# A change to a kernel

A Trainium2 kernel in raw Bass. Each change is traced through the code before it is run; then its result is given, and at the end why.

## The inputs

From the reference program:

~~~python
kernel_name = 'mk_conv_preact_d2_conv_nchw32_r4_a6f6dc'
_drawn_inputs = setup_inputs
def setup_inputs(seed: int=0):
    np.random.seed(seed)
    _w = jnp.asarray
    def _rec_inputs():
        import jax
        import jax.numpy as jnp
        _gk = jax.random.key(seed)
        x = -0.0003482 + 1 * jax.random.normal(jax.random.fold_in(_gk, 1), (16, 32, 48, 48), jnp.float32)
        return x
    x = _rec_inputs()
    def _L0_conv_setup():
        import jax, jax.numpy as jnp
        import numpy as np
        K = 9
        PAD = 4
        N_OUT, C_IN = (32, 32)
        def _gaussian_kernels(weight, k):
            sx, sy = (weight[..., 0], weight[..., 1])
            rad = weight[..., 2] / 180.0 * jnp.pi
            c, s = (jnp.cos(rad), jnp.sin(rad))
            sx2, sy2 = (sx * sx, sy * sy)
            a = c * c * sx2 + s * s * sy2
            b = c * s * (sx2 - sy2)
            d = s * s * sx2 + c * c * sy2
            det = a * d - b * b
            ia, ib, id_ = (d / det, -b / det, a / det)
            ax = jnp.arange(k, dtype=jnp.float32) - k // 2
            xx = ax[None, :]
            yy = ax[:, None]
            q = ia[..., None, None] * (xx * xx) + 2.0 * ib[..., None, None] * (xx * yy) + id_[..., None, None] * (yy * yy)
            ker = jnp.exp(-0.5 * q)
            return ker / jnp.sum(ker, axis=(-2, -1), keepdims=True)
        key = jax.random.key(seed)
        k1, k2, k3, k4, k5 = jax.random.split(key, 5)
        x = jax.random.normal(k1, (16, C_IN, 48, 48), jnp.float32)
        sx = jax.random.uniform(k2, (N_OUT, C_IN), jnp.float32, 0.2, 4.0)
        sy = jax.random.uniform(k3, (N_OUT, C_IN), jnp.float32, 0.2, 4.0)
        th = jax.random.uniform(k4, (N_OUT, C_IN), jnp.float32, 0.0, 2.0 * np.pi)
        weight = jnp.stack([sx, sy, th], axis=-1)
        bias = jax.random.normal(k5, (N_OUT,), jnp.float32) * 0.01
        return {'x': x, 'weight': weight, 'bias': bias}
    _L0_conv_all = _L0_conv_setup()
    _L0_conv_in = {k: v for k, v in _L0_conv_all.items() if k in ('weight', 'bias')}
    del _L0_conv_all
    def _L1_conv_setup():
        import jax, jax.numpy as jnp
        import numpy as np
        key = jax.random.key(seed)
        k1, k2 = jax.random.split(key)
        x = jax.random.normal(k1, (8, 32, 63, 63), dtype=jnp.float32)
        weight = jax.random.normal(k2, (32, 32, 5, 5), dtype=jnp.float32)
        return {'x': x, 'weight': weight}
    _L1_conv_all = _L1_conv_setup()
    _L1_conv_in = {k: v for k, v in _L1_conv_all.items() if k in ('weight',)}
    del _L1_conv_all
    return {'x': x, 'L0_conv_weight': _L0_conv_in['weight'], 'L0_conv_bias': _L0_conv_in['bias'], 'L1_conv_weight': _L1_conv_in['weight']}
def setup_inputs(seed=0):
    import zlib
    import numpy as np
    out = dict(_drawn_inputs(seed))
    spreads = {}
    factors = {'L0_conv_bias': 8.0}
    for name, (base, spread) in spreads.items():
        noise = np.random.default_rng([zlib.crc32(name.encode()), seed]).standard_normal(out[name].shape)
        drawn = base * np.exp(spread * noise) if base else spread * noise
        out[name] = jnp.asarray(drawn.astype(out[name].dtype))
    for name, factor in factors.items():
        out[name] = (out[name] * factor).astype(out[name].dtype)
    return out
~~~

## The kernel

This version passes the check below. Parts that the changes do not touch are left out, as marked.

~~~python
from contextlib import ExitStack
import numpy as np
import concourse.bass as bass
from concourse import mybir
ALU = mybir.AluOpType
ACT = mybir.ActivationFunctionType
AX_X, AX_XY = mybir.AxisListType.X, mybir.AxisListType.XY
F32 = mybir.dt.float32
F16 = mybir.dt.float16
BF16 = mybir.dt.bfloat16
I32 = mybir.dt.int32
P = 128
B, C, H, W = 16, 32, 48, 48
RB = P // C
T = H // RB
IMG = 2
NP = B // IMG
NQ = NP // 2
QI = 2 * IMG
# ... lines 20 to 24 left out
PAD1 = 4
G1 = 3
GROUP_ORDER = (1, 0, 2)
KB1, KB2 = 3, 2
NE = KB1 * RB
NW2 = KB2 * RB
OUTN = 384
# ... lines 32 to 41 left out
OWN = (1, 2, 0, 3, 4)
# ... lines 43 to 50 left out
OUT_FACTORS = (1 / 2, -1 / 2, 1.0, -1.0)
NF = len(OUT_FACTORS)
EPS = 1e-5
ROUND = 12582912.0
ROOT_BITS = float(0x5F3759DF + 6 * 2**23)
TWO_PI = 6.2831850
SMALL = 9
JUNK = C * KB2 * RB * K2 // 2
# ... lines 59 to 65 stand in the diff
    yy = (RB * (e // RB) - e % RB + kr - PAD1).astype(np.float32)
    mask = np.where(np.abs(yy) <= PAD1, 0.0, -1e30).astype(np.float32)
# ... lines 68 to 74 stand in the diff
            return ctx.enter_context(nc.sbuf_tensor(name, shape, dt))
        def sem(name):
            return ctx.enter_context(nc.semaphore(name))
        X = sb("X", [P, NP * PAIR])
# ... lines 79 to 93 left out
        mb = {c: sb(f"mb{c}", [P, OUTN]) for c in (1, 2)}
        ps = {c: sb(f"ps{c}", [P, OUTN]) for c in (1, 2)}
        pd = {c: sb(f"pd{c}", [P, OUTN]) for c in (1, 2)}
        bias_c = {c: sb(f"bias{c}", [P, 1]) for c in (1, 2)}
        warm = sb("warm", [P, 1])
        junk = sb("junk", [P, 2, JUNK], BF16)
        sums = {c: sb(f"sums{c}", [P, 2 * QI]) for c in (1, 2)}
# ... lines 101 to 110 stand in the diff
        rnd = sb("rnd", [P, 2, C])
        rnd2 = sb("rnd2", [P, 2, C])
        frac = sb("frac", [P, 2, C])
        sc = sb("sc", [P, 2, C])
        scq = rnd
        wq = sb("wq", [P, 2, C])
# ... lines 117 to 128 stand in the diff
        stage = sb("stage", [P, C, NW2 * K2])
        g2t = sb("g2t", [P, 4, K2, P])
# ... lines 131 to 136 left out
        banks = ctx.enter_context(nc.psum_tensor("banks", [P, 8, 512], F32))
# ... lines 138 to 140 left out
        x_loaded = [sem(f"x_loaded{n}") for n in range(NP)]
        tab_loaded = sem("tab_loaded")
        prm_loaded = sem("prm_loaded")
        bias_loaded = sem("bias_loaded")
        stage_loaded = sem("stage_loaded")
        z_loaded = [sem(f"z_loaded{b}") for b in range(2)]
        stored = sem("stored")
        pads_zero = sem("pads_zero")
        consts_set = sem("consts_set")
        ones_set = sem("ones_set")
        weights_added = sem("weights_added")
        plain_sums = sem("plain_sums")
        sums_done = {c: sem(f"sums{c}_done") for c in (1, 2)}
        stat_mm = sem("stat_mm")
        stat_read = sem("stat_read")
        small = {c: sem(f"small{c}") for c in (1, 2)}
        first_step_done = sem("first_step_done")
        std_done = {c: sem(f"std{c}_done") for c in (1, 2)}
        norm_done = {c: sem(f"norm{c}_done") for c in (1, 2)}
        parts_done = sem("parts_done")
        s_done = {c: sem(f"s{c}_done") for c in (1, 2)}
        turning = sem("turning")
        turned = {(i, part): sem(f"turned{i}{part}") for i in MIRROR for part in ("h", "l")}
        hi_done = {c: sem(f"hi{c}_done") for c in (1, 2)}
        lo_done = {c: sem(f"lo{c}_done") for c in (1, 2)}
        conv_mm = {c: sem(f"conv{c}_mm") for c in (1, 2)}
        m_read = {c: sem(f"m_read{c}") for c in (1, 2)}
# ... lines 168 to 174 stand in the diff
        wl1_done = sem("wl1_done")
        sums2_ready = sem("sums2_ready")
        ends2_ready = sem("ends2_ready")
        wh2_done = sem("wh2_done")
        wl2_done = sem("wl2_done")
# ... lines 180 to 211 left out
        def slot(j):
            return work[:, SLOT[j] * K1 * P:(SLOT[j] + 1) * K1 * P].rearrange("p (k e) -> p k e", k=K1)
        def weight1(i):
            return block1(0) if i == 0 else slot(i)
        def per_output(v, n):
            return v[:, :].unsqueeze(1).to_broadcast([P, n, C])
        def per_row(v):
# ... lines 219 to 224 stand in the diff
            return stage[:, :, :].rearrange("p o (e j) -> p j e o", j=K2)[:, :, e0:e0 + RB, :]
        def w2_at(i):
# ... lines 227 to 229 left out
        PADDED2 = ((1, 1 + W, 1, 0, W, 1), (0, W2, W2 - 1, 1, 3, 1), (W + 1, W + 3, 1, W - 2, W - 4, -1))
# ... lines 231 to 235 left out
        MARK = {}
        @block.sync
        def _(sp):
            def load(n):
                sp.dma_start(pair(n), dram_pair(x, n)).then_inc(x_loaded[n], 16)
            def shift(n):
                zf, src = Z[n % 2], pair(n)
                sp.wait_ge(out_done[1], 20 * (n // 2 + 1))
                wait(sp, norm_done[2], IMG * (n - 1))
                done = z_loaded[n % 2]
                sp.dma_start(zf[C:P, 0:PAIR], src[0:P - C, :]).then_inc(done, 16)
                sp.dma_start(zf[0:C, ROW:ROW + PAIR], src[P - C:P, :]).then_inc(done, 16)
# ... lines 248 to 252 left out
            def turn(at, i, part, w):
                sp.wait_ge(turning, at + 1)
                for k in range(RB):
                    sp.dma_start(w[1][(RB - 1 - k) * C:(RB - k) * C, i, :],
                                 turn_at[k * C:(k + 1) * C, at % 4, :]).then_inc(turned[i, part], 16)
# ... lines 258 to 267 stand in the diff
                turn(2 * at, i, "h", wh)
                turn(2 * at + 1, i, "l", wl)
            for qd in range(NQ):
# ... lines 271 to 276 left out
            sp.wait_ge(out_done[2], 5 * NP - 1)
            sp.dma_start(tile_rows(dram_pair(out, NP - 1))[:, :, 0:2 * ROW], tile_rows(pair(NP - 1))[:, :, 0:2 * ROW]).then_inc(stored, 16)
            sp.wait_ge(stored, 16 * (NP + 1))
        @block.vector
        def _(dve):
            count = [0]
            def done(ins):
                count[0] += 1
                ins.then_inc(dve_w, 1)
            def stage_end():
                dve.wait_ge(dve_w, count[0])
            tt, ts, stt = nc.vector.tensor_tensor, nc.vector.tensor_scalar, nc.vector.scalar_tensor_tensor
            def angles():
                dve.wait_ge(prm_loaded, 16)
                done(ts(turn[:, 0, :], prm[:, :, 2], 1.0 / 360.0, None, ALU.mult))
                done(ts(turn[:, 1, :], prm[:, :, 2], 1.0 / 360.0, 0.25, ALU.mult, ALU.add))
                stage_end()
                done(ts(rnd[:, :, :], turn[:, :, :], ROUND, None, ALU.add))
                stage_end()
                done(ts(rnd2[:, :, :], rnd[:, :, :], -ROUND, None, ALU.add))
                stage_end()
                done(tt(frac[:, :, :], turn[:, :, :], rnd2[:, :, :], ALU.subtract))
# ... lines 299 to 355 stand in the diff
                dve.wait_ge(exp_done, at + 1)
                at = slice(3 * g, 3 * g + 3)
                done(tt(slot(2)[:, at, :], block1(0)[:, at, :], block1(2)[:, at, :], ALU.add))
# ... lines 359 to 371 stand in the diff
                done(nc.vector.reciprocal(krec[:, :], ksum[:, :]))
                MARK["krec"] = count[0]
            def kernel_scale():
                dve.wait_ge(dve_w, MARK["krec"])
                done(ts(rs[:, :], krec[:, :], W_SCALE, None, ALU.mult))
                MARK["scale1"] = count[0]
# ... lines 378 to 381 left out
            def scaled(v, key, first=0, taps=K1):
                at = slice(first, first + taps)
                dve.wait_ge(dve_w, MARK["scale1"])
# ... lines 385 to 389 left out
            def low_kernel(k):
                i = OWN[k]
                for at, g in enumerate(GROUP_ORDER if k == 0 else (0,)):
                    dve.wait_ge(wh1_done, at + 1 if k == 0 else G1 + k)
                    at = slice(3 * g, 3 * g + 3) if k == 0 else slice(0, K1)
                    tt(wl[1][:, i, :].rearrange("p (k e) -> p k e", k=K1)[:, at, :], weight1(i)[:, at, :],
                       wh[1][:, i, :].rearrange("p (k e) -> p k e", k=K1)[:, at, :], ALU.subtract).then_inc(wl1_done, 1)
# ... lines 397 to 400 left out
            def layer2_scale():
                dve.wait_ge(stat_mm, READS.index("mean") + 1)
                ts(wclamp[:, :], WMEAN, 1e-30, None, ALU.max).then_inc(stat_read, 1)
# ... lines 404 to 412 left out
            def low_layer2():
                dve.wait_ge(sums2_ready, 2)
                dve.wait_ge(ends2_ready, 2)
                for k, i in enumerate(S2):
                    dve.wait_ge(wh2_done, k + 1)
                    stt(wl[2][:, i, :], flat2(g2t[:, i, :, :]), wsc[:, 0:1], wh[2][:, i, :], ALU.mult,
                        ALU.subtract).then_inc(wl2_done, 1)
            def first_stats():
# ... lines 421 to 437 left out
                stt(gof[1][:, :], mean, -1.0, rcp[1][:, :], ALU.mult, ALU.mult).then_inc(small[1], 1)
            def small_stats(c, n):
# ... lines 440 to 446 left out
                stt(msq[c][:, :], mean, -1.0, mean, ALU.mult, ALU.mult).then_inc(small[c], 2)
# ... lines 448 to 450 left out
                ts(vare[c][:, :], var[c][:, :], 0.0, EPS, ALU.max, ALU.add).then_inc(small[c], 1)
# ... lines 452 to 454 left out
                stt(msq[c][:, :], vare[c][:, :], -0.5 / (X_SCALE * X_SCALE), rcp[c][:, :], ALU.mult, ALU.mult).then_inc(small[c], 1)
# ... lines 456 to 458 left out
                stt(gsc[c][:, :], var[c][:, :], 1.5, rcp[c][:, :], ALU.add, ALU.mult).then_inc(small[c], 1)
                dve.wait_ge(small[c], at + 8)
                stt(gof[c][:, :], mean, -1.0, gsc[c][:, :], ALU.mult, ALU.mult).then_inc(small[c], 1)
# ... lines 462 to 476 left out
            def stream1(qd, i):
                wait(dve, hi_done[1], 8 * qd)
                wait(dve, lo_done[1], 8 * qd)
                if i in (1, 2):
                    parts_at(qd, 2)
                    ins = tt(s1_at(i), even("U"), odd("U"), ALU.add if i == 1 else ALU.subtract)
                elif i == 0:
                    parts_at(qd, 5)
                    ins = stt(s1_at(0), even("A"), -5.25, s1_at(0), ALU.mult, ALU.add)
                elif i == 7:
                    parts_at(qd, 6)
                    ins = stt(s1_at(7), odd("B"), -5.25, s1_at(7), ALU.mult, ALU.add)
                elif i in (3, 4):
                    parts_at(qd, 7)
                    ins = stt(s1_at(i), even("U"), 0.5, odd("U"), ALU.mult, ALU.add if i == 3 else ALU.subtract)
                else:
                    parts_at(qd, 8)
                    ins = stt(s1_at(i), odd("A"), 0.5 if i == 5 else -0.5, even("A"), ALU.mult, ALU.add)
                ins.then_inc(s_done[1], 1)
            def ends1(qd):
                wait(dve, hi_done[1], 8 * qd)
                wait(dve, lo_done[1], 8 * qd)
                part(tt(s1_at(0), d1(0), d1(6), ALU.subtract))
                part(tt(s1_at(7), d1(7), d1(1), ALU.subtract))
            def wide1(qd):
                parts_at(qd, 4)
                dve.wait_ge(s_done[1], 8 * qd + 2)
                part(stt(part_two("U"), part_two("B"), 4.0, part_two("A"), ALU.mult, ALU.add))
                dve.wait_ge(s_done[1], 8 * qd + 3)
                parts_at(qd, 7)
                part(stt(part_two("A"), part_two("A"), 4.0, part_two("B"), ALU.mult, ALU.add))
            def low_half(c, n, k):
# ... lines 509 to 512 left out
                tt(lo[c][:, i, :], src, hi[c][:, i, :], ALU.subtract).then_inc(lo_done[c], 1)
            def streams2(n):
                dve.wait_ge(norm_done[2], IMG * (n + 1))
                wait(dve, hi_done[2], 4 * n)
                wait(dve, lo_done[2], 4 * n)
                tt(tiled2(s32_2[:, 1, :]), d2(n, 1), d2(n, 2), ALU.add).then_inc(s_done[2], 1)
                tt(tiled2(s32_2[:, 2, :]), d2(n, 2), d2(n, 1), ALU.subtract).then_inc(s_done[2], 1)
                tt(tiled2(s32_2[:, 0, :]), d2(n, 0), d2(n, 2), ALU.subtract).then_inc(s_done[2], 1)
                tt(tiled2(s32_2[:, 3, :]), d2(n, 1), d2(n, 3), ALU.subtract).then_inc(s_done[2], 1)
# ... lines 522 to 528 stand in the diff
                dve.wait_ge(m_read[1], 3 * qd + g + 1)
                wait(dve, out_done[1], 20 * qd + (0, 6, 14)[g])
                stt(ps[1][:, :], product1(k), f, mb[1][:, :], ALU.mult, ALU.add).then_inc(mid_done[1], 1)
                stt(pd[1][:, :], product1(k), -f, mb[1][:, :], ALU.mult, ALU.add).then_inc(mid_done[1], 1)
            def rows1(qd, g):
                for which, src, factors in ((0, ps, EVEN_ROWS), (1, pd, ODD_ROWS)):
                    dve.wait_ge(mid_done[1], 6 * qd + 2 * g + which + 1)
                    for i in range(3):
                        k = 2 * i + which
                        if g > 0:
                            dve.wait_ge(out_done[1], 20 * qd + 8 if g == 1 else 20 * qd + 8 + 3 * which + i + 1)
                        stt(out1(qd, k), tiled1(src[1][:, :]), factors[g][i], out1(qd, k), ALU.mult, ALU.add).then_inc(out_done[1], 1)
            def end1(qd, k):
                row = 0 if k == 2 else M1 - 1
                dve.wait_ge(conv_mm[1], 8 * qd + k + 1)
                dve.wait_ge(out_done[1], 20 * qd + 6)
                stt(out1(qd, row), tiled1(product1(k)), UNIT, out1(qd, row), ALU.mult, ALU.add).then_inc(out_done[1], 1)
            def middle2(n):
                dve.wait_ge(conv_mm[2], 4 * n + 2)
                dve.wait_ge(m_read[2], n + 1)
                wait(dve, out_done[2], 5 * n)
                stt(ps[2][:, :], product2(n, 1), osc2[:, 0:1], mb[2][:, :], ALU.mult, ALU.add).then_inc(mid_done[2], 1)
                stt(pd[2][:, :], product2(n, 1), osc2[:, 1:2], mb[2][:, :], ALU.mult, ALU.add).then_inc(mid_done[2], 1)
            def rows2(n):
                for k, (src, m) in enumerate(((ps, 1), (pd, 2), (ps, 1))):
                    dve.wait_ge(mid_done[2], 2 * n + m)
                    tt(out2(n, k), out2(n, k), tiled2(src[2][:, :]), ALU.add).then_inc(out_done[2], 1)
            def end2(n, k):
                row = 0 if k == 2 else M2 - 1
                dve.wait_ge(conv_mm[2], 4 * n + k + 1)
                dve.wait_ge(out_done[2], 5 * n + (1 if k == 2 else 3))
                stt(out2(n, row), tiled2(product2(n, k)), osc2[:, k:k + 1], out2(n, row), ALU.mult, ALU.add).then_inc(out_done[2], 1)
            def last_plain_sum(i):
                dve.wait_ge(out_done[1], 20 * NQ)
                dve.wait_ge(stat_mm, READS.index((2, NQ - 2)) + 1)
                nc.vector.tensor_reduce(sums[2][:, i:i + 1], image(2 * NQ - 2 + i // IMG, i % IMG), AX_XY, ALU.add).then_inc(plain_sums, 1)
            def streams1_near(qd):
                outer_sum1(qd)
                inner1(qd)
                near1(qd)
# ... lines 569 to 578 stand in the diff
            def low_halves(c, n, ks):
                for k in ks:
                    low_half(c, n, k)
            def first_quad():
# ... lines 583 to 595 stand in the diff
                inner1(0)
                kernel_scale()
                stream1(0, 1)
                scaled(slot(1), ("weights1", 1), 3, 3)
                scaled(slot(1), ("weights1", 0), 0, 3)
                block_sums(2, 2)
                dve.wait_ge(dve_w, MARK["blocks", 2])
# ... lines 603 to 607 left out
                dve.wait_ge(dve_w, MARK["block1"])
# ... lines 609 to 621 left out
                dve.wait_ge(dve_w, MARK["block2"])
# ... lines 623 to 630 left out
                dve.wait_ge(dve_w, MARK["weights", 3])
# ... lines 632 to 657 left out
            def second_quad():
# ... lines 659 to 670 left out
                rows1(1, 1)
                streams2(1)
                low_halves(2, 1, range(2))
                middle1(1, 2)
                rows1(1, 2)
                low_halves(2, 1, range(2, 4))
# ... lines 677 to 739 stand in the diff
                    last_plain_sum(i)
                middle2(n)
                rows2(n)
                low_halves(2, n + 1, range(2))
                end2(n, 2)
                low_halves(2, n + 1, range(2, 4))
# ... lines 746 to 755 left out
                middle2(n + 2)
                rows2(n + 2)
                low_halves(2, n + 3, range(2))
                end2(n + 2, 2)
                low_halves(2, n + 3, range(2, 4))
                end2(n + 2, 3)
# ... lines 762 to 774 stand in the diff
                if qd > 0:
                    act.wait_ge(stat_mm, READS.index((c, qd - 1)) + 1)
                waste = junk[:, c - 1, 0:T * W].rearrange("p (t x) -> p t x", t=T)
                kinds = ((1, ACT.Square),) if shared else ((0, ACT.Identity), (1, ACT.Square))
                count = len(kinds) * images[0]
                for i in images:
                    n, m = 2 * qd + i // IMG, i % IMG
                    if c == 1:
                        act.wait_ge(x_loaded[n], 16)
                    for kind, function in kinds:
                        wait(act, sums_done[c], 2 * QI * qd + count)
                        col = QI * kind + i
                        nc.scalar.activation(waste, image(n, m), function,
                                             accum_out=sums[c][:, col:col + 1]).then_inc(sums_done[c], 1)
                        count += 1
            def standard_deviation(c, qd):
                act.wait_ge(small[c], SMALL * qd + 4)
                nc.scalar.activation(std[c][:, :], vare[c][:, :], ACT.Sqrt,
                                     scale=1.0 / (X_SCALE * X_SCALE)).then_inc(std_done[c], 1)
            def normalise1(qd, images=range(QI)):
                act.wait_ge(small[1], SMALL * (qd + 1))
                wait(act, s_done[1], 8 * qd)
                act.wait_ge(pads_zero, 2)
                for i in images:
                    h, m = i // IMG, i % IMG
                    for t in range(TILES1):
                        dst = P1[:, TILES1 * h + t, :].rearrange("p (r m x) -> p r m x", m=IMG, x=W)[:, 1 - t:ROWS1 - t, m, :]
                        src = image(2 * qd + h, m)[:, (M1 - 1) * t:(M1 - 1) * t + ROWS1 - 1, :]
                        ins = nc.scalar.activation(dst, src, ACT.Identity, bias=gof[1][:, i:i + 1], scale=gsc[1][:, i:i + 1])
                    ins.then_inc(norm_done[1], 1)
            def normalise2(n):
                qd = n // 2
                act.wait_ge(small[2], SMALL * (qd + 1))
                act.wait_ge(z_loaded[n % 2], ZDMA * 16 * (n // 2 + 1))
                wait(act, s_done[2], 4 * (n - 1))
                for m in range(IMG):
                    i = (n % 2) * IMG + m
                    src = Z[n % 2].rearrange("p (t m x) -> p t m x", m=IMG, x=W)[:, :, m, :]
                    dst = P2[n % 2].rearrange("p (t m x) -> p t m x", m=IMG, x=W2)[:, :, m, :]
                    for d0, d1_, ds_, s0, s1, ss in PADDED2:
                        ins = nc.scalar.activation(dst[:, :, d0:d1_:ds_], src[:, :, s0:s1:ss], ACT.Identity,
                                                   bias=gof[2][:, i:i + 1], scale=gsc[2][:, i:i + 1])
                    ins.then_inc(norm_done[2], 1)
# ... lines 818 to 824 left out
            def high_halves(c, n, ks):
                for k in ks:
                    high_half(c, n, k)
            def read_m1(qd, g):
                k = (0, 4, 6)[g]
                act.wait_ge(conv_mm[1], 8 * qd + k + 1)
                wait(act, mid_done[1], 6 * qd + 2 * g)
                src = banks[:, BANKS1[k], 0:OUTN]
                nc.scalar.activation(mb[1][:, :], src, ACT.Identity, bias=bias_c[1 if g == 0 else 2][:, 0:1],
                                     scale=FIRST1[g]).then_inc(m_read[1], 1)
# ... lines 835 to 845 stand in the diff
                dst = wh[1][:, i, :].rearrange("p (k e) -> p k e", k=K1)
                if k == 0:
                    for g in groups:
                        act.wait_ge(dve_w, MARK["weights1", g])
                        at = slice(3 * g, 3 * g + 3)
                        nc.scalar.copy(dst[:, at, :], weight1(i)[:, at, :]).then_inc(wh1_done, 1)
                else:
                    act.wait_ge(dve_w, MARK["weights", i])
                    nc.scalar.copy(dst, weight1(i)).then_inc(wh1_done, 1)
            def turn_kernel(at, i, part):
                own = MIRROR[i]
                count = G1 + OWN.index(own)
                act.wait_ge(wh1_done if part is wh else wl1_done, count)
# ... lines 859 to 873 left out
            def high_layer2():
                act.wait_ge(dve_w, MARK["scale2"])
                act.wait_ge(sums2_ready, 2)
                act.wait_ge(ends2_ready, 2)
                for i in S2:
                    nc.scalar.mul(wh[2][:, i, :], flat2(g2t[:, i, :, :]), wsc[:, 0:1]).then_inc(wh2_done, 1)
            act.wait_ge(dve_w, MARK["angle"])
# ... lines 881 to 899 left out
            act.wait_ge(bias_loaded, 16)
# ... lines 901 to 934 left out
            high_halves(2, 1, range(2))
            normalise1(2, range(2, 4))
            high_halves(2, 1, range(2, 4))
            channel_sums(1, 3)
            read_m2(1)
            high_halves(1, 2, range(2))
# ... lines 941 to 972 stand in the diff
            channel_sums(2, NQ - 1, range(2), shared=True)
            high_halves(2, n + 1, range(2, 3))
            channel_sums(2, NQ - 1, range(2, 4), shared=True)
            high_halves(2, n + 1, range(3, 4))
            standard_deviation(2, NQ - 1)
            read_m2(n + 1)
# ... lines 979 to 987 left out
        def _(pool):
            for h in range(2):
                nc.gpsimd.memset(P1[:, TILES1 * h, 0:ROW], 0.0)
# ... lines 991 to 1002 stand in the diff
                at = READS.index(key)
                if at > 0:
                    pe.wait_ge(first_step_done, 1)
                wait(pe, stat_read, at - 1)
            def stats(c, qd):
                shared = c == 2 and qd == NQ - 1
# ... lines 1009 to 1018 left out
            def conv1(qd, k):
                i = S1[k]
                dst = banks[:, BANKS1[k], 0:OUTN].rearrange("p (r x) -> p r x", x=W)
# ... lines 1022 to 1024 left out
                first = (1, 0, 2)
                for part, (wbuf, xbuf) in enumerate(((wh, hi), (wh, lo), (wl, hi))):
# ... lines 1027 to 1030 left out
                    for at, t in enumerate(taps):
                        if qd == 0 and part != 1 and at == 0 and i in MIRROR:
                            pe.wait_ge(turned[i, "h" if part == 0 else "l"], 16 * RB)
                        elif qd == 0 and part != 1 and (at % 3 == 0 if k == 0 else at == 0):
                            done = wh1_done if part == 0 else wl1_done
                            pe.wait_ge(done, at // G1 + 1 if k == 0 else G1 + OWN.index(i))
                        dx = t - PAD1
                        o0, o1 = max(0, -dx), W - max(0, dx)
                        src = xbuf[1][:, i, :].rearrange("p (r x) -> p r x", x=W)
                        ins = nc.tensor.matmul(dst[:, :, o0:o1], wbuf[1][:, i, t * P:(t + 1) * P], src[:, :, o0 + dx:o1 + dx],
                                               start=(part == 0 and at == 0), stop=(part == 2 and at == K1 - 1))
# ... lines 1042 to 1048 stand in the diff
                    if part == 1:
                        pe.wait_ge(lo_done[2], 4 * n + k + 1)
                    src = xbuf[2][:, i, :].rearrange("p (r x) -> p r x", x=W2)
# ... lines 1052 to 1063 left out
            def layer1(qd, k):
                bank = BANKS1[k]
                if bank in held:
                    pe.wait_ge(*held[bank])
# ... lines 1068 to 1074 stand in the diff
                    pe.wait_ge(wh2_done, k + 1)
                    pe.wait_ge(wl2_done, k + 1)
                conv2(n, k)
                held[bank] = READ2[k](n)
            pe.wait_ge(tab_loaded, 16)
# ... lines 1080 to 1112 left out
def kernel(x, L0_conv_weight, L0_conv_bias, L1_conv_weight):
# ... lines 1114 to 1120 left out
    arrays = {
        "x": np.ascontiguousarray(np.asarray(x).reshape(NP, IMG, C, T, RB, W).transpose(4, 2, 0, 3, 1, 5).reshape(P, NP * PAIR)),
        "w0": np.ascontiguousarray(np.tile(np.asarray(L0_conv_weight).transpose(1, 0, 2), (RB, 1, 1))),
        "bias": np.ascontiguousarray(np.tile(np.asarray(L0_conv_bias), RB).reshape(P, 1)),
# ... lines 1125 to 1134 left out
~~~

## The check

Each version is built for the chip and then run in the instruction-level simulator with its race detector on. The run must end, and the outputs must be finite and agree with the reference within bounds. A version can fail by a data race, a semaphore race, a deadlock, NaN or inf, wrong values, a read of memory that it has not written, or a refusal by the build. The simulator fills memory that was never written with NaN and refuses most reads of bytes that still belong to an earlier tile.

## Change 1, to the kernel above

~~~diff
--- before.py
+++ after.py
@@ -59,7 +59,7 @@
 WARMING = 13
 ZDMA = 6
 BANKS1 = (0, 1, 2, 3, 4, 0, 1, 5)
-BANKS2 = ((6, 2, 3, 0), (1, 4, 5, 6))
+BANKS2 = ((6, 2, 3, 0), (1, 4, 5, 6)) * 3 + ((2, 3, 0, 1), (4, 5, 6, 2))
 def table_constants():
     kr = np.arange(P)[:, None] // C
     e = np.arange(NE)[None, :]
@@ -68,7 +68,8 @@
     grp = (np.arange(P) % C) // (C // GROUPS)
     gm = (grp[:, None] == grp[None, :]).astype(np.float32) / np.float32(N_GROUP)
     fac = np.tile(np.array(OUT_FACTORS) / (X_SCALE * W_SCALE), (P, 1))
-    return np.concatenate([yy, yy * yy, mask, gm, fac], axis=1).astype(np.float32)
+    squares = np.tile(np.arange(1, PAD1 + 1) ** 2, (P, 1))
+    return np.concatenate([yy, yy * yy, mask, gm, fac, squares], axis=1).astype(np.float32)
 def build(nc, x, w0, bias, w1, tables, out):
     with ExitStack() as ctx:
         def sb(name, shape, dt=F32):
@@ -101,10 +102,11 @@
         mom = {c: sb(f"mom{c}", [P, 2, QI]) for c in (1, 2)}
         msq, var, vare, std, rcp, gsc, gof = ({c: sb(f"{k}{c}", [P, QI]) for c in (1, 2)}
                                               for k in ("msq", "var", "vare", "std", "rcp", "gsc", "gof"))
-        tab = sb("tab", [P, 3 * NE + P + NF])
+        tab = sb("tab", [P, 3 * NE + P + NF + PAD1])
         yy_t, yy2_t, mask_t = (tab[:, i * NE:(i + 1) * NE] for i in range(3))
         group_t = tab[:, 3 * NE:3 * NE + P]
-        factor_t = tab[:, 3 * NE + P:]
+        factor_t = tab[:, 3 * NE + P:3 * NE + P + NF]
+        squares_t = tab[:, 3 * NE + P + NF:]
         osc2 = sb("osc2", [P, NF])
         prm = sb("prm", [P, C, 3])
         turn = sb("turn", [P, 2, C])
@@ -117,12 +119,9 @@
         q = sb("q", [P, 16, C])
         bt = s32_1[:, 4, :].rearrange("p (e o) -> p e o", o=C)
         ca = s32_1[:, 0:4, :]
-        def ca_rows(k):
-            return ca[:, k - 1, :].rearrange("p (e o) -> p e o", o=C)
-        ak = sb("ak", [P, 4, C])
+        ak = sb("ak", [P, PAD1, C])
         arg = sb("arg", [P, K1, NE * C])
         ker = arg
-        ksg = sb("ksg", [P, G1, C])
         ksum = sb("ksum", [P, C])
         krec = sb("krec", [P, C])
         rs = sb("rs", [P, C])
@@ -168,7 +167,6 @@
         mid_done = {c: sem(f"mid{c}_done") for c in (1, 2)}
         out_done = {c: sem(f"out{c}_done") for c in (1, 2)}
         dve_w = sem("dve_w")
-        exponents_pool = sem("exponents_pool")
         sin_done = sem("sin_done")
         exp_done = sem("exp_done")
         wh1_done = sem("wh1_done")
@@ -219,6 +217,7 @@
             return v.unsqueeze(2).to_broadcast([P, NE, C])
         def per_chan(v):
             return v.unsqueeze(1).to_broadcast([P, NE, C])
+        twice = slot(4)[:, 0:G1, :]
         centre = arg[:, PAD1, :].rearrange("p (e o) -> p e o", o=C)
         def block2(b):
             e0 = (KB2 - 1 - b) * RB
@@ -258,10 +257,10 @@
             def store(n):
                 sp.wait_ge(out_done[2], 5 * (n + 1))
                 sp.dma_start(dram_pair(out, n), pair(n)).then_inc(stored, 16)
+            sp.dma_start(prm[:, :, :], w0).then_inc(prm_loaded, 16)
             load(0)
             load(1)
             sp.dma_start(stage[:, :, :], w1).then_inc(stage_loaded, 16)
-            sp.dma_start(bias_c[1][:, :], bias).then_inc(bias_loaded, 16)
             for n in range(2, NP):
                 load(n)
             for at, i in enumerate(MIRROR):
@@ -299,57 +298,51 @@
                 MARK["angle"] = count[0]
             def covariance():
                 mul = ALU.mult
-                done(tt(wq[:, 0, :], prm[:, :, 0], prm[:, :, 0], mul))
-                done(tt(wq[:, 1, :], prm[:, :, 1], prm[:, :, 1], mul))
+                done(tt(wq[:, :, :], prm[:, :, 0:2].rearrange("p o a -> p a o"), prm[:, :, 0:2].rearrange("p o a -> p a o"), mul))
+                stage_end()
+                done(tt(q[:, 5, :], wq[:, 0, :], wq[:, 1, :], ALU.subtract))
                 dve.wait_ge(sin_done, 1)
                 done(tt(scq[:, :, :], sc[:, :, :], sc[:, :, :], mul))
                 done(tt(q[:, 0, :], sc[:, 0, :], sc[:, 1, :], mul))
                 stage_end()
-                done(tt(q[:, 1, :], scq[:, 1, :], wq[:, 0, :], mul))
-                done(tt(q[:, 2, :], scq[:, 0, :], wq[:, 1, :], mul))
-                done(tt(q[:, 3, :], scq[:, 0, :], wq[:, 0, :], mul))
-                done(tt(q[:, 4, :], scq[:, 1, :], wq[:, 1, :], mul))
-                done(tt(q[:, 5, :], wq[:, 0, :], wq[:, 1, :], ALU.subtract))
-                stage_end()
-                done(tt(q[:, 6, :], q[:, 1, :], q[:, 2, :], ALU.add))
-                done(tt(q[:, 7, :], q[:, 3, :], q[:, 4, :], ALU.add))
+                done(tt(q[:, 1:5, :].rearrange("p (a b) o -> p a b o", a=2), wq[:, :, :].unsqueeze(2).to_broadcast([P, 2, 2, C]),
+                        scq[:, :, :].unsqueeze(1).to_broadcast([P, 2, 2, C]), mul))
                 done(tt(q[:, 8, :], q[:, 0, :], q[:, 5, :], mul))
                 stage_end()
+                done(tt(q[:, 6:8, :], q[:, 2:0:-1, :], q[:, 3:5, :], ALU.add))
+                done(tt(q[:, 10, :], q[:, 8, :], q[:, 8, :], mul))
+                stage_end()
                 done(tt(q[:, 9, :], q[:, 6, :], q[:, 7, :], mul))
-                done(tt(q[:, 10, :], q[:, 8, :], q[:, 8, :], mul))
                 stage_end()
                 done(tt(q[:, 11, :], q[:, 9, :], q[:, 10, :], ALU.subtract))
                 stage_end()
                 done(nc.vector.reciprocal(q[:, 12, :], q[:, 11, :]))
                 stage_end()
-                done(stt(q[:, 13, :], q[:, 7, :], -0.5, q[:, 12, :], mul, mul))
-                done(tt(q[:, 14, :], q[:, 8, :], q[:, 12, :], mul))
-                done(stt(q[:, 15, :], q[:, 6, :], -0.5, q[:, 12, :], mul, mul))
-                stage_end()
-                MARK["quadratic"] = count[0]
+                done(stt(q[:, 13:15, :], q[:, 6:8, :], -0.5, q[:, 12, :].unsqueeze(1).to_broadcast([P, 2, C]), mul, mul))
+                done(tt(q[:, 15, :], q[:, 8, :], q[:, 12, :], mul))
+                stage_end()
             def exponent_parts():
                 mul = ALU.mult
                 dve.wait_ge(tab_loaded, 16)
-                done(tt(centre, per_row(yy2_t), per_chan(q[:, 15, :]), mul))
-                for k in range(1, 5):
-                    done(ts(ak[:, k - 1, :], q[:, 13, :], float(k * k), None, mul))
+                done(tt(centre, per_row(yy2_t), per_chan(q[:, 13, :]), mul))
+                done(tt(ak[:, :, :], squares_t.unsqueeze(2).to_broadcast([P, PAD1, C]),
+                        q[:, 14, :].unsqueeze(1).to_broadcast([P, PAD1, C]), mul))
                 stage_end()
                 done(tt(centre, centre, per_row(mask_t), ALU.add))
-                stage_end()
-                MARK["centre"] = count[0]
-                for k in (3, 2, 1):
-                    done(tt(ca_rows(k), centre, per_chan(ak[:, k - 1, :]), ALU.add))
-                    MARK["offset", k] = count[0]
+                done(tt(bt[:, :, :], per_row(yy_t), per_chan(q[:, 15, :]), mul))
+                stage_end()
+            def offsets(first, last):
+                n = last - first + 1
+                at = slice(first - 1, last)
+                done(tt(ca[:, at, :].rearrange("p k (e o) -> p k e o", o=C), centre.unsqueeze(1).to_broadcast([P, n, NE, C]),
+                        ak[:, at, :].unsqueeze(2).to_broadcast([P, n, NE, C]), ALU.add))
+                MARK["offsets"] = count[0]
+                stage_end()
             def exponents(g):
                 btf = bt[:, :, :].rearrange("p e o -> p (e o)")
                 for t in range(3 * g, 3 * g + 3):
                     k = t - PAD1
                     if k != 0:
-                        if abs(k) == PAD1:
-                            dve.wait_ge(exponents_pool, 2)
-                        else:
-                            dve.wait_ge(exponents_pool, 1)
-                            dve.wait_ge(dve_w, MARK["offset", abs(k)])
                         done(stt(arg[:, t, :], btf, float(k), ca[:, abs(k) - 1, :], ALU.mult, ALU.add))
                 MARK["exponents", g] = count[0]
             def block_sums(g, at):
@@ -359,13 +352,11 @@
                 stage_end()
                 done(tt(slot(1)[:, at, :], slot(2)[:, at, :], block1(1)[:, at, :], ALU.add))
                 MARK["blocks", g] = count[0]
-            def tap_sums(g):
-                dve.wait_ge(dve_w, MARK["blocks", g])
-                at = slice(3 * g, 3 * g + 3)
-                done(nc.vector.tensor_reduce(ksg[:, g, :], slot(1)[:, at, :].rearrange("p k (r o) -> p o (k r)", o=C), AX_X, ALU.add))
             def kernel_sum():
-                stage_end()
-                done(stt(ksum[:, :], ksg[:, 0, :], 2.0, ksg[:, 1, :], ALU.mult, ALU.add))
+                dve.wait_ge(dve_w, MARK["blocks", 0])
+                done(stt(twice, slot(1)[:, 0:3, :], 2.0, slot(1)[:, 3:6, :], ALU.mult, ALU.add))
+                stage_end()
+                done(nc.vector.tensor_reduce(ksum[:, :], twice.rearrange("p k (r o) -> p o (k r)", o=C), AX_X, ALU.add))
                 MARK["ksum"] = count[0]
             def kernel_reciprocal():
                 dve.wait_ge(dve_w, MARK["ksum"])
@@ -522,7 +513,7 @@
             def product1(k):
                 return banks[:, BANKS1[k], 0:OUTN]
             def product2(n, k):
-                return banks[:, BANKS2[n % 2][k], 0:OUTN]
+                return banks[:, BANKS2[n][k], 0:OUTN]
             def middle1(qd, g):
                 k, f = (1, 5, 7)[g], FIRST1[g]
                 dve.wait_ge(conv_mm[1], 8 * qd + k + 1)
@@ -569,10 +560,11 @@
                 stream1(qd, 1)
                 stream1(qd, 2)
                 far1(qd)
-            def streams1_far(qd):
+            def streams1_ends(qd):
                 ends1(qd)
                 stream1(qd, 0)
                 stream1(qd, 7)
+            def streams1_wide(qd):
                 wide1(qd)
                 for i in (3, 4, 5, 6):
                     stream1(qd, i)
@@ -583,13 +575,14 @@
                 angles()
                 covariance()
                 exponent_parts()
+                offsets(1, 1)
                 exponents(1)
+                offsets(2, PAD1)
                 exponents(0)
                 first_stats()
                 exponents(2)
                 for at, g in enumerate((1, 0)):
                     block_sums(g, at)
-                    tap_sums(g)
                 kernel_sum()
                 outer_sum1(0)
                 kernel_reciprocal()
@@ -677,63 +670,62 @@
                 evict2(0)
                 streams1_near(2)
                 low_halves(1, 2, range(2))
-                ends1(2)
-                stream1(2, 0)
-                stream1(2, 7)
+                streams1_ends(2)
                 low_halves(1, 2, range(2, 4))
                 middle2(1)
                 rows2(1)
-                wide1(2)
-                for i in (3, 4, 5, 6):
-                    stream1(2, i)
+                small_stats(1, 3)
+                streams1_wide(2)
                 low_halves(1, 2, range(4, 8))
                 end2(1, 2)
                 end2(1, 3)
-                small_stats(1, 3)
             def evict2(n):
                 middle2(n)
                 rows2(n)
                 end2(n, 2)
                 end2(n, 3)
-            def layer2_pairs(qd):
-                a, b = 2 * qd - 4, 2 * qd - 3
-                middle2(a)
-                rows2(a)
-                low_halves(2, b, range(2))
-                end2(a, 2)
-                low_halves(2, b, range(2, 4))
-                end2(a, 3)
-                middle2(b)
-                rows2(b)
-                end2(b, 2)
-                end2(b, 3)
-            def step(qd):
-                a, b = 2 * qd - 4, 2 * qd - 3
-                if qd > 2:
-                    layer2_pairs(qd)
-                small_stats(2, qd - 1)
-                if qd + 1 < NQ:
-                    streams1_near(qd + 1)
-                middle1(qd, 0)
-                rows1(qd, 0)
-                streams2(a + 2)
-                low_halves(2, a + 2, range(4))
-                if qd + 1 < NQ:
-                    low_halves(1, qd + 1, range(2))
-                end1(qd, 2)
-                end1(qd, 3)
-                if qd + 1 < NQ:
-                    streams1_far(qd + 1)
-                    low_halves(1, qd + 1, range(2, 4))
-                middle1(qd, 1)
-                rows1(qd, 1)
-                streams2(b + 2)
-                if qd + 1 < NQ:
-                    low_halves(1, qd + 1, range(4, 6))
-                middle1(qd, 2)
-                rows1(qd, 2)
-                if qd + 1 < NQ:
-                    low_halves(1, qd + 1, range(6, 8))
+            def third_quad():
+                small_stats(2, 1)
+                middle1(2, 0)
+                rows1(2, 0)
+                end1(2, 2)
+                end1(2, 3)
+                streams2(2)
+                low_halves(2, 2, range(4))
+                middle1(2, 1)
+                rows1(2, 1)
+                streams1_near(3)
+                low_halves(1, 3, range(2))
+                streams2(3)
+                middle1(2, 2)
+                rows1(2, 2)
+                low_halves(2, 3, range(2))
+                middle2(2)
+                rows2(2)
+                low_halves(2, 3, range(2, 4))
+                end2(2, 2)
+                end2(2, 3)
+            def fourth_quad():
+                streams1_ends(3)
+                low_halves(1, 3, range(2, 4))
+                middle2(3)
+                rows2(3)
+                streams1_wide(3)
+                low_halves(1, 3, range(4, 8))
+                end2(3, 2)
+                end2(3, 3)
+                small_stats(2, 2)
+                middle1(3, 0)
+                rows1(3, 0)
+                streams2(4)
+                low_halves(2, 4, range(4))
+                end1(3, 2)
+                end1(3, 3)
+                middle1(3, 1)
+                rows1(3, 1)
+                streams2(5)
+                middle1(3, 2)
+                rows1(3, 2)
             def last_steps():
                 n = 2 * NQ - 4
                 for i in range(QI):
@@ -762,13 +754,13 @@
                 evict2(n + 3)
             first_quad()
             second_quad()
-            for qd in range(2, NQ):
-                step(qd)
+            third_quad()
+            fourth_quad()
             last_steps()
         @block.scalar
         def _(act):
-            act.dma_start(prm[:, :, :], w0).then_inc(prm_loaded, 16)
             act.dma_start(tab[:, :], tables).then_inc(tab_loaded, 16)
+            act.dma_start(bias_c[1][:, :], bias).then_inc(bias_loaded, 16)
             def channel_sums(c, qd, images=range(QI), shared=False):
                 if c == 2:
                     act.wait_ge(out_done[1], 20 * (qd + 1))
@@ -835,11 +827,10 @@
             def read_m2(n):
                 act.wait_ge(conv_mm[2], 4 * n + 1)
                 wait(act, mid_done[2], 2 * n)
-                nc.scalar.activation(mb[2][:, :], banks[:, BANKS2[n % 2][0], 0:OUTN], ACT.Identity,
+                nc.scalar.activation(mb[2][:, :], banks[:, BANKS2[n][0], 0:OUTN], ACT.Identity,
                                      bias=bias_c[2][:, 0:1], scale=osc2[:, 0:1]).then_inc(m_read[2], 1)
             def kernel_exponentials(g):
-                act.wait_ge(exponents_pool, 2)
-                act.wait_ge(dve_w, MARK["exponents", g])
+                act.wait_ge(dve_w, max(MARK["exponents", g], MARK["offsets"]))
                 nc.scalar.activation(ker[:, 3 * g:3 * g + 3, :], arg[:, 3 * g:3 * g + 3, :], ACT.Exp).then_inc(exp_done, 1)
             def high_kernel(k, groups=GROUP_ORDER):
                 i = OWN[k]
@@ -941,32 +932,32 @@
             channel_sums(2, 1, range(2))
             high_halves(1, 2, range(2, 4))
             channel_sums(2, 1, range(2, 4))
+            standard_deviation(1, 3)
             high_halves(1, 2, range(4, 8))
-            standard_deviation(1, 3)
-            for qd in range(2, NQ):
-                a, b = 2 * qd - 4, 2 * qd - 3
-                if qd > 2:
-                    read_m2(a)
-                    high_halves(2, b, range(4))
-                    read_m2(b)
-                    channel_sums(2, qd - 1)
-                standard_deviation(2, qd - 1)
-                read_m1(qd, 0)
-                if qd + 1 < NQ:
-                    normalise1(qd + 1)
-                normalise2(a + 2)
-                high_halves(2, a + 2, range(4))
-                if qd + 1 < NQ:
-                    high_halves(1, qd + 1, range(2))
-                normalise2(b + 2)
-                if qd + 1 < NQ:
-                    high_halves(1, qd + 1, range(2, 4))
-                read_m1(qd, 1)
-                if qd + 1 < NQ:
-                    high_halves(1, qd + 1, range(4, 6))
-                read_m1(qd, 2)
-                if qd + 1 < NQ:
-                    high_halves(1, qd + 1, range(6, 8))
+            read_m1(2, 0)
+            normalise1(3, range(2))
+            standard_deviation(2, 1)
+            normalise2(2)
+            high_halves(2, 2, range(4))
+            normalise1(3, range(2, 4))
+            read_m1(2, 1)
+            normalise2(3)
+            high_halves(1, 3, range(2))
+            read_m1(2, 2)
+            read_m2(2)
+            high_halves(2, 3, range(4))
+            channel_sums(2, 2, range(2))
+            high_halves(1, 3, range(2, 4))
+            read_m2(3)
+            channel_sums(2, 2, range(2, 4))
+            high_halves(1, 3, range(4, 8))
+            read_m1(3, 0)
+            standard_deviation(2, 2)
+            normalise2(4)
+            high_halves(2, 4, range(4))
+            normalise2(5)
+            read_m1(3, 1)
+            read_m1(3, 2)
             n = 2 * NQ - 4
             read_m2(n)
             high_halves(2, n + 1, range(2))
@@ -991,12 +982,6 @@
                 nc.gpsimd.memset(P1[:, TILES1 * h + 1, (ROWS1 - 1) * ROW:], 0.0).then_inc(pads_zero, 1)
             nc.gpsimd.memset(bias_c[2][:, :], 0.0).then_inc(consts_set, 1)
             nc.gpsimd.memset(ones[:, :], 1.0 / P).then_inc(ones_set, 1)
-            tt = nc.gpsimd.tensor_tensor
-            pool.wait_ge(tab_loaded, 16)
-            pool.wait_ge(dve_w, MARK["quadratic"])
-            tt(bt[:, :, :], per_row(yy_t), per_chan(q[:, 14, :]), ALU.mult).then_inc(exponents_pool, 1)
-            pool.wait_ge(dve_w, MARK["centre"])
-            tt(ca_rows(4), centre, per_chan(ak[:, 3, :]), ALU.add).then_inc(exponents_pool, 1)
         @block.tensor
         def _(pe):
             def bank7(key):
@@ -1042,7 +1027,7 @@
                 ins.then_inc(conv_mm[1], 1)
             def conv2(n, k):
                 i = S2[k]
-                dst = banks[:, BANKS2[n % 2][k], 0:OUTN].rearrange("p (r x) -> p r x", x=W)
+                dst = banks[:, BANKS2[n][k], 0:OUTN].rearrange("p (r x) -> p r x", x=W)
                 for part, (wbuf, xbuf) in enumerate(((wh, hi), (wh, lo), (wl, hi))):
                     if part == 0:
                         pe.wait_ge(hi_done[2], 4 * n + k + 1)
@@ -1068,7 +1053,7 @@
                 conv1(qd, k)
                 held[bank] = READ1[k](qd)
             def layer2(n, k):
-                bank = BANKS2[n % 2][k]
+                bank = BANKS2[n][k]
                 if bank in held:
                     pe.wait_ge(*held[bank])
                 if n == 0:
~~~

### Trace

1. The diff, hunk by hunk.
- `BANKS2` grows from two rows to eight; every use becomes `BANKS2[n]`.
- `tab` gains four columns, `squares_t`.
- `ca_rows` and `ksg` go; `twice` is a view of `slot(4)`.
- `exponents_pool` and its two Pool instructions go.
- `prm` loads from SP; `bias_c[1]` loads from ACT.
- `covariance`, `exponent_parts`, `offsets` and `exponents` are rewritten over `wq`, `q`, `ak`, `centre`, `bt` and `ca`.
- `kernel_sum` adds before it reduces.
- DVE and ACT orders for quads 2 and 3 change, with `small_stats(1, 3)` and `standard_deviation(1, 3)` earlier.

2. Tables. The host concatenates 3·12 + 128 + 4 + 4 = 172 columns and `tab` is [P, 172]. `factor_t` stops at column 168, so it stays four wide for `osc2`. `squares_t` holds 1, 4, 9, 16. Every reader on DVE follows `dve.wait_ge(tab_loaded, 16)`. `prm_loaded` and `bias_loaded` each still have one increment of 16. These agree.

3. Covariance. `sc` row 0 is the sine and row 1 the cosine, from the 0.25 turn. The broadcast product gives q1 = sx²s², q2 = sx²c², q3 = sy²s², q4 = sy²c². The slice `q[:, 2:0:-1, :]` is rows 2, 1, so q6 = q2+q3 = c²sx²+s²sy² and q7 = q1+q4 = s²sx²+c²sy². Both equal the old q6 and q7. Then q13 = -0.5·q6/det, q14 = -0.5·q7/det, q15 = q8/det. The consumers moved alike: `centre` takes q13 (formerly q15), `ak` takes q14 (formerly q13), `bt` takes q15 (formerly q14). The values match.

4. Are same-engine reads ordered? The Trainium skill's VectorE page says the DRAIN does not make a read after write safe. q5 follows a `stage_end` after `wq`. q8 reads q0 and q5, both before the next `stage_end`. q10 reads q8 one stage later, q9 reads q6:8 one stage later, q11 another stage on. `q[:, 13:15]` follows the wait on q12. Nothing is missing.

5. Operand forms. The widest new ones have three free dimensions: `[P, 2, 2, C]` and `[P, n, NE, C]`. `ca` row width is 12·32 = 384, so `(e o)` splits. All of them are fp32 in SBUF. A negative step is already used in `PADDED2`.

6. Offsets. `exponent_parts` ends with `stage_end` after masked `centre` and `bt`. `offsets(1, 1)` writes ca row 0 and waits; `exponents(1)` uses k = -1 and 1, both row 0. `offsets(2, 4)` writes rows 1 to 3 and waits; `exponents(0)` uses k = -4, -3, -2 and `exponents(2)` uses 2, 3, 4. Question: can ACT's in-place Exp of group 1 overwrite `arg[:, 4]` while `offsets(2, 4)` still reads it? ACT waits `max(MARK["exponents", 1], MARK["offsets"])`, and `MARK["offsets"]` is the count after the second call. It cannot.

7. Kernel sum. Inside `block_sums`, `at` is rebound to `slice(3 * g, 3 * g + 3)`, so slot(1)[0:3] is group 0 and [3:6] group 1. Group 1 was issued first, so waiting for `MARK["blocks", 0]` covers both. The result is 2·group0 + group1, as before. `twice` is written before its read, with `stage_end` between. In it r steps 32 and k steps 128 = 4·32, so `(k r)` merges. Later DVE writes to slot(4) follow the reciprocal chain. The map of `work` is left out, so an alias of slot(4) used at that time cannot be excluded here.

8. Banks. Eight rows serve NP = 8. n=4: 6,2,3,0; n=5: 1,4,5,6; n=6: 2,3,0,1; n=7: 4,5,6,2. `layer2` waits `held[bank]` and then stores the new reader. For n=6, bank 2 waits on the reader of (4, 1) and bank 1 on the reader of (5, 0). For n=7, bank 2 waits on the reader of (6, 0), which is `read_m2(6)`. ACT and DVE index the same table. The skill's PSUM page requires guarding by bank, and `held` does so.

9. Early `small_stats(1, 3)`. It waits for PE's statistics and, inside, for `std_done`. ACT reaches `standard_deviation(1, 3)` after `channel_sums(2, 1)` and before `high_halves(1, 2, range(4, 8))`, which need `streams1_wide(2)`. DVE issues the statistics before that, so these two do not cross. READS order stays (1,3) before (2,1). A cycle would need PE to put stats(1,3) behind conv1(2, 4..7); those PE lines are left out.

10. Third quad. ACT does `read_m1(2, 0)` and half of `normalise1(3)` before `standard_deviation(2, 1)`. `normalise1(3)` needs small[1] ≥ 36 and s_done[1] ≥ 24, both supplied in quad two. `small_stats(2, 1)` on DVE waits for that std, and ACT needs nothing later from DVE first. ACT's `high_halves(2, 2, range(4))` takes hi_done[2] to 12 and the low halves take lo_done[2] to 12, as `streams2(3)` requires. `normalise1(3, range(2, 4))` precedes `read_m1(2, 1)`, so `streams1_near(3)` finds its image data. ACT's `high_halves(1, 3, range(2))` waits for streams that DVE issues before `middle1(2, 2)`; closed.

11. Between quads. `read_m2(2)` needs conv2(2, 0) and mid_done[2] ≥ 4. `high_halves(2, 3, range(4))` needs `streams2(3)`, already issued. conv2(2, 3) on bank 0 needs `middle1(2, 1)`, earlier on DVE. `high_halves(1, 3, range(2, 4))` follows `streams1_ends(3)`, which waits on nothing ACT does later. `high_halves(1, 3, range(4, 8))` need wide streams behind `middle2(3)`, whose `read_m2(3)` is already issued on ACT. `channel_sums` split by images restarts with count = 2·2 = 4, giving the right serial count. It reads pairs 4 and 5 while layer two updates pairs 2 and 3.

12. Fourth quad. `read_m1(3, 0)` comes before `standard_deviation(2, 2)`; conv1(3, 0) on bank 0 needs `end2(2, 3)`, earlier on DVE. `normalise2(5)` waits s_done[2] ≥ 16, given by `streams2(3)`. `streams2(5)` waits 20 of hi and lo, given by pair 4. Per-semaphore order of `mid_done`, `out_done` and `parts_done` is kept: rows1(qd, 0), end1 twice, then groups 1 and 2.

13. Weighing. The arithmetic, marks and bank guards all close. The riskiest new access is the Exp over `arg[:, 4]`, closed by the `max(...)` wait. What remains open is the PE order against the early `small_stats(1, 3)`, and the alias of `slot(4)`; no printed line shows a fault in either. The forecast is a pass.

Verdict before the run: it passes the check (chance of passing: 79 in 100).

### Result

The version passed the check. It also gave the right result on a Trainium2 chip.

## Why change 1 passed

A near version failed with a data race:

~~~text
RaceCondition: Single-core race (core 0)
WRITE(arg) without proper synchronization with prior op READ(arg) which is DVE instruction #26, but this WRITE is only synchronized with DVE instructions through #25.
Prior Instruction I-215 : DVE TensorTensor out=[dt.float32@s32_1_set+384:[[3072, 128], [1, 1152]]] in=[dt.float32@arg_set+1536:[[3456, 128], [0, 3], [1, 384]], dt.float32@ak_set+32:[[128, 128], [32, 3], [0, 12], [1, 32]]] op=AluOpType.add  update:S[dve_w]++1
[cut]
~~~

From that version to this one:

~~~diff
--- before.py
+++ after.py
@@ -337,4 +337,5 @@
                 done(tt(ca[:, at, :].rearrange("p k (e o) -> p k e o", o=C), centre.unsqueeze(1).to_broadcast([P, n, NE, C]),
                         ak[:, at, :].unsqueeze(2).to_broadcast([P, n, NE, C]), ALU.add))
+                MARK["offsets"] = count[0]
                 stage_end()
             def exponents(g):
@@ -830,5 +831,5 @@
                                      bias=bias_c[2][:, 0:1], scale=osc2[:, 0:1]).then_inc(m_read[2], 1)
             def kernel_exponentials(g):
-                act.wait_ge(dve_w, MARK["exponents", g])
+                act.wait_ge(dve_w, max(MARK["exponents", g], MARK["offsets"]))
                 nc.scalar.activation(ker[:, 3 * g:3 * g + 3, :], arg[:, 3 * g:3 * g + 3, :], ACT.Exp).then_inc(exp_done, 1)
             def high_kernel(k, groups=GROUP_ORDER):
~~~

The place most easily broken is row 4 of `arg`. `centre` is `arg[:, PAD1, :]`, and `ker = arg`, so the Exp for group 1 overwrites rows 3 to 5 in place. After `exponents(1)`, DVE still reads `centre` in `offsets(2, PAD1)`.

Counting `done` calls: `angles` makes 5, `covariance` 13 more (18), `exponent_parts` 4 (22), `offsets(1, 1)` is 23, `exponents(1)` is 24 and 25, and `offsets(2, PAD1)` is 26. The near version waited only for `MARK["exponents", g]`, which is 25 for group 1. Its message names that pair: the prior op is DVE #26, a TensorTensor reading `arg_set+1536` (4·384, the centre row) with step 0 and count 3, and the write to `arg` is synchronised only through #25.

This version records `MARK["offsets"] = count[0]`, left at 26 by the second call, and ACT waits `max(MARK["exponents", g], MARK["offsets"])`. The Exp therefore starts after the read of `centre` has completed.

The rule comes from the code and the message: an in-place write on another engine must be ordered after the completion of the last read, not only after the producer's. The skill's architecture page agrees that engines run in parallel and only semaphores order them. The near version on a chip: not run.

The trace in hindsight. Step 6 decided it: it asked whether the Exp of group 1 could overwrite `arg[:, 4]` under `offsets(2, 4)` and closed it with the `max(...)` wait, the very line the near version lacked. It did not count the increments; they are 25 for `exponents(1)` and 26 for the read. Step 7 left open an alias of `slot(4)` in the unprinted map of `work`, and steps 8, 9, 11 and 12 leaned on left-out PE order and reader tables. The pass settles those doubts for this version in the simulator, and the chip gave the right result.

To carry over. When a change splits or delays reads of a buffer that another engine later overwrites in place, count the semaphore increments and check that the overwriting instruction waits for the last read, not only for the writes it consumes.
